# A change to a kernel

A Trainium2 kernel in raw Bass. Each change is traced through the code before it is run; then its result is given, and at the end why.

## The inputs

From the reference program:

~~~python
kernel_name = 'mk_conv_attn_hybrid_d4_conv_nchw512_r4_17e2eb'
~~~

The reference program's inputs, by name, type and shape:

~~~text
x: float32 [2, 128, 32, 32]
L0_conv_bn1_g: float32 [128]
L0_conv_bn1_b: float32 [128]
L0_conv_bn2_g: float32 [128]
L0_conv_bn2_b: float32 [128]
L0_conv_qw: float32 [8, 16, 16]
L0_conv_kw: float32 [8, 16, 16]
L0_conv_vw: float32 [8, 16, 16]
L0_conv_out_w: float32 [128, 128]
L0_conv_out_b: float32 [128]
L0_conv_off_dw_w: float32 [16, 1, 6, 6]
L0_conv_off_dw_b: float32 [16]
L0_conv_off_pw_w: float32 [2, 16]
L0_conv_cpb_w1: float32 [2, 32]
L0_conv_cpb_b1: float32 [32]
L0_conv_cpb_w2: float32 [32, 32]
L0_conv_cpb_b2: float32 [32]
L0_conv_cpb_w3: float32 [32, 1]
L0_conv_cpb_b3: float32 [1]
L0_conv_mlp_w1: float32 [512, 128]
L0_conv_mlp_b1: float32 [512]
L0_conv_mlp_w2: float32 [128, 512]
L0_conv_mlp_b2: float32 [128]
L1_conv_gn_w: float32 [128]
L1_conv_gn_b: float32 [128]
L1_conv_wq: float32 [128, 128]
L1_conv_bq: float32 [128]
L1_conv_wk: float32 [128, 128]
L1_conv_bk: float32 [128]
L1_conv_wv: float32 [128, 128]
L1_conv_bv: float32 [128]
L1_conv_wo: float32 [128, 128]
L1_conv_bo: float32 [128]
L2_attn_W_qkv: float32 [128, 384]
L2_attn_rel_table: float32 [257, 16]
L2_attn_W_out: float32 [128, 128]
L2_attn_b_out: float32 [128]
L2_ffn_W1: float32 [512, 128]
L2_ffn_b1: float32 [512]
L2_ffn_W2: float32 [512, 512]
L2_ffn_b2: float32 [512]
L2_ffn_W3: float32 [128, 512]
L2_ffn_b3: float32 [128]
L3_attn_Wq: float32 [64, 128]
L3_attn_Wk: float32 [64, 128]
L3_attn_Wv: float32 [128, 128]
L3_attn_Wg: float32 [128, 128]
L3_attn_Wgk1: float32 [16, 128]
L3_attn_Wgk2: float32 [64, 16]
L3_attn_bgk2: float32 [64]
L3_attn_g_norm_w: float32 [32]
L3_attn_Wo: float32 [128, 128]
L3_ffn_expert_sel: float32 [32, 128]
L3_ffn_keys: float32 [32, 128, 32]
L3_ffn_values: float32 [32, 32, 128]
~~~

## The kernel

This version passes the check below. Parts that the changes do not touch are left out, as marked.

~~~python
from contextlib import ExitStack
import numpy as np
import concourse.bass as bass
from concourse import mybir
F32 = mybir.dt.float32
I32 = mybir.dt.int32
ALU = mybir.AluOpType
ACT = mybir.ActivationFunctionType
AX = mybir.AxisListType
P = 128
NB = 2
PIX = 1024
T = NB * PIX
CH = 512
# ... lines 15 to 24 left out
    def sem(self, name):
        if name not in self.sems:
            self.sems[name] = self.nc.alloc_semaphore("%s_%d" % (name, self.number))
        return self.sems[name]
# ... lines 29 to 45 left out
        self.eng, self.sem, self.n = eng, sem, 0
# ... lines 47 to 55 left out
class Pack:
    def __init__(self):
        self.parts, self.at, self.n = [], {}, 0
    def add(self, name, a):
# ... lines 60 to 62 left out
        self.at[name] = (self.n, a.shape[0], a.shape[1])
# ... lines 64 to 67 left out
class Weights:
    def __init__(self, tile, at):
        self.tile, self.at = tile, at
    def __getitem__(self, name):
        c, rows, n = self.at[name]
        return self.tile[0:rows, c:c + n]
HEADS = 8
DH = 16
HW = 32
HK = 8
KEYS = HK * HK
# ... lines 79 to 83 left out
HALF = PIX // 2
# ... lines 85 to 91 left out
def l0_pack(w):
# ... lines 93 to 97 left out
    p.add("off_dw_w", np.tile(L("off_dw_w").reshape(DH, TAPS), (HEADS, 1)))
# ... lines 99 to 102 left out
    pw = np.zeros((HEADS, DH, 2, HEADS, 4), np.float32)
# ... lines 104 to 108 left out
    for c in range(2):
        for q in range(PAIRS):
            for g in range(2):
                for half in range(2):
                    for low in range(2):
                        w1[c, :, q, g, half, low, q, low, g, half] = L("cpb_w1")[c]
# ... lines 115 to 127 left out
    p.add("pmask", (rows[:, None] // DH % 2 == np.arange(2)).astype(np.float32))
    p.add("gmask", np.repeat(np.eye(HEADS, dtype=np.float32), DH, axis=0))
# ... lines 130 to 147 left out
WITH_SAMPLE = (2, 1, 2, 1, 1, 1, 1, 1)
# ... lines 149 to 163 left out
def l0_prepare(st, block, X, PS, W, first, rest, KM, VT, Q, A, WORK, NF, x_in, x_dram):
    sb, sem = st.sb, st.sem
# ... lines 166 to 168 left out
    part = lambda at, n: SPARE[:, at:at + n]
# ... lines 170 to 191 left out
    CONV, ZED, GRID_X, GRID_Y, SAMPLE, KVB = 4, 5, 6, 4, 6, 7
# ... lines 193 to 203 left out
    def _(dve):
# ... lines 205 to 246 left out
        got = PS[:, SAMPLE:SAMPLE + NB, 0:P].rearrange("p b (g k) -> p b g k", g=2)
        link(dve.tensor_scalar(kv[:], got[:, :, 0], W["pmask"][:, 0:1], None, ALU.mult))
        dve.scalar_tensor_tensor(kv[:], got[:, :, 1], W["pmask"][:, 1:2], kv[:], ALU.mult, ALU.add).then_inc(sem("kv"), 1)
# ... lines 250 to 255 left out
        for b in range(NB):
            m = bc(W["gmask"], 2, KEYS)
            dve.scalar_tensor_tensor(KM[:, b], bc(PS[:, KVB, b * KEYS:(b + 1) * KEYS], 1, HEADS), DH ** -0.5, m,
# ... lines 259 to 261 left out
    def _(act):
# ... lines 263 to 266 left out
        act.activation(XN[:, PIX:T], X[:, PIX:T], ACT.Identity, bias=W["bn1_b"], scale=s1[:, 0:1]
# ... lines 268 to 274 left out
        act.activation(off[:].rearrange("p b k -> p (b k)"), PS[:, CONV, 0:NB * KEYS], ACT.Gelu,
                       bias=W["off_dw_b"]).then_inc(sem("off"), 1)
# ... lines 277 to 284 left out
        act.activation(hy[:, 0], flat2(PS[:, GRID_X:GRID_X + 2]), ACT.Abs, bias=W["minus_x"]).then_inc(sem("ax"), 1)
        act.wait_ge(sem("ax"), 1)
        act.activation(hx[:], hy[:, 0], ACT.Relu, bias=1.0, scale=-1.0).then_inc(sem("hx"), 1)
# ... lines 288 to 292 left out
        act.activation(mag[:], mag[:], ACT.Ln, bias=1.0).then_inc(sem("logs"), 1)
        act.wait_ge(sem("hx"), 1)
        def hat(c):
            if c >= 2:
                act.wait_ge(sem("wt"), c - 1)
            act.activation(hy[:, c % 2], flat2(PS[:, GRID_Y:GRID_Y + 2]), ACT.Abs, bias=W["minus_y"][:, c:c + 1]
                           ).then_inc(sem("ay"), 1)
            act.wait_ge(sem("ay"), c + 1)
            act.activation(hy[:, c % 2], hy[:, c % 2], ACT.Relu, bias=1.0, scale=-1.0).then_inc(sem("hy"), 1)
        def a_out(u):
# ... lines 303 to 305 left out
            act.activation(A[:, n // 2, (n % 2) * 16:(n % 2) * 16 + 16].rearrange("p u q -> p (u q)"),
                           PS[:, 2 * b], ACT.Identity, bias=W["cpb_b1"]).then_inc(sem("a_act"), 1)
# ... lines 308 to 325 left out
    def _(pe):
# ... lines 327 to 339 left out
        for c in range(2):
            for b in range(NB):
                r = 32 * (NB * c + b)
                ins = pe.matmul(PS[r:r + 32, ZED, 0:KEYS], W["off_pw"][:, 32 * c:32 * c + 32], off[:, b], start=True,
                                stop=True, tile_position=(0, r), skip_group_check=True)
# ... lines 345 to 378 left out
        def sample(c):
            pe.wait_ge(sem("wt"), c + 1)
            for b in range(NB):
                for q in range(PAIRS):
                    r = 32 * q
                    ins = pe.matmul(PS[r:r + 32, SAMPLE + b, 0:P], XT[:, b * 8 + c, r:r + 32],
                                    wt[:, c % 2, b * CH + q * P:b * CH + (q + 1) * P], start=(c == 0), stop=(c == 7),
                                    tile_position=(0, r), skip_group_check=True)
# ... lines 387 to 389 left out
        for c in range(8):
            at = 2 + sum(WITH_SAMPLE[:c])
            for u in range(at, at + WITH_SAMPLE[c]):
# ... lines 393 to 398 left out
        pe.matmul(PS[:, KVB, 0:NB * KEYS], W["kw"], kflat, start=True, stop=True, skip_group_check=True)
        pe.matmul(PS[:, KVB, NB * KEYS:2 * NB * KEYS], W["vw"], kflat, start=True, stop=True, skip_group_check=True
# ... lines 401 to 415 left out
def l0_scores(st, block, PS, W, KM, Q, A, WORK, NF, SALL):
    sb, sem = st.sb, st.sem
# ... lines 418 to 420 left out
    RING = NB * PAIRS * 4 * P
    B = WORK[:, 0:2 * RING].rearrange("p (r n i x) -> p r n i x", r=2, n=NB * PAIRS, i=4)
    at = lambda k, n: WORK[:, RING + k * 2 * HALF:RING + (k + n) * 2 * HALF]
    H2R = at(0, 3).rearrange("p (s j q) -> p s j q", s=3, q=HALF)
    H2M = at(3, 3).rearrange("p (s j q) -> p s j q", s=3, q=HALF)
    H1R = at(6, 6).rearrange("p (s u q) -> p s u q", s=3, q=HALF)
    H1M = at(12, 4).rearrange("p (s u q) -> p s u q", s=2, q=HALF)
# ... lines 428 to 430 left out
    rows = lambda half: slice(16 * half, 16 * half + 16)
# ... lines 432 to 441 left out
    def _(pool):
        for c in range(CYCLES):
            n, half, i = place(c)
# ... lines 445 to 451 left out
            b = B[:, 0, n, i].rearrange("p (u y) -> p u y", y=HW)[:, :, rows(half)]
            pool.tensor_tensor(image(H1R[:, (c + 1) % 3]), bc(a, 2, 16), bc(b, 3, HW), ALU.add).then_inc(sem("added"), 1)
    @block.scalar
    def _(act):
        act.wait_ge(sem("negb2"), 1)
        act.wait_ge(sem("c"), 2)
        act.activation(NEGC[:, :, PAIRS:].rearrange("p j n i y -> p j (n i y)"), PS[:, 4:8], ACT.Identity,
                       bias=negb2[:], scale=-1.0).then_inc(sem("negc_act"), 1)
# ... lines 460 to 465 left out
        def relu2(c, part):
# ... lines 467 to 469 left out
            act.activation(H2R[:, (2 * c + part) % 3], PS[:, RELU:RELU + 2], ACT.Relu,
                           bias=W["cpb_b2"]).then_inc(sem("h2_relu"), 1)
# ... lines 472 to 480 left out
    def _(dve):
# ... lines 482 to 487 left out
        def max1(c):
            if c >= CYCLES:
                return
            n, half, i = place(c)
# ... lines 492 to 499 left out
        def max2(c, part):
            n, half, i = place(c)
# ... lines 502 to 505 left out
            dve.tensor_tensor(image(H2M[:, (2 * c + part) % 3]), image(PS[:, MAX + j:MAX + j + 2]),
                              bc(NEGC[:, j:j + 2, n, i, rows(half)], 3, HW), ALU.max).then_inc(sem("h2_max"), 1)
        def tile_out(h):
            dve.wait_ge(sem("l3_max"), 4 * (h + 1))
            n, half = divmod(h, 2)
            d = bc(D[:, n, rows(half)], 2, HW)
# ... lines 512 to 526 left out
    def _(pe):
# ... lines 528 to 536 left out
        def constants():
            pe.wait_ge(sem("negc_dve"), 1)
            pe.wait_ge(sem("negc_act"), 1)
            for i in range(4):
                for j in range(4):
                    ins = pe.matmul(PS[32 * j:32 * j + 32, ACC, 0:NB * PAIRS * HW],
                                    W["cpb_w3"][:, (2 * i + 1) * HID:(2 * i + 2) * HID], NEGC[:, j, :, i],
                                    start=(i == 0), stop=(i == 3), tile_position=(0, 32 * j), skip_group_check=True)
            ins.then_inc(sem("d"), 1)
        def negb(h):
            n, half = divmod(h, 2)
# ... lines 548 to 550 left out
            for low in range(2):
                k = 2 * q + low
                ins = pe.matmul(PS[:, NEGB, low * 256:low * 256 + 256], W["cpb_w1"][r:r + 32, k * P:(k + 1) * P],
                                NF[r:r + 32].rearrange("p (k y) -> p k y", y=HW)[:, :, rows(half)], start=True,
                                stop=True, tile_position=(r, 0), skip_group_check=True)
# ... lines 556 to 576 left out
        def query_keys(h):
            n, half = divmod(h, 2)
# ... lines 579 to 583 left out
            pe.matmul(PS[:, ACC], KM[:, b, 2 * q:2 * q + 2].rearrange("p g k -> p (g k)"),
                      Q[:, b * PIX + half * HALF:b * PIX + half * HALF + HALF], start=True, stop=False,
                      skip_group_check=True)
        def layer3_relu(c):
# ... lines 588 to 591 left out
            for j in range(4):
                ins = pe.matmul(PS[32 * j:32 * j + 32, ACC], W["cpb_w3"][:, 2 * i * HID:(2 * i + 1) * HID],
                                H2R[:, (2 * c + j // 2) % 3, j % 2], start=False, stop=False,
                                tile_position=(0, 32 * j), skip_group_check=True)
            ins.then_inc(sem("l3_relu"), 1)
        def layer3_max(c):
            i = c % 4
            pe.wait_ge(sem("h2_max"), 2 * (c + 1))
            for j in range(4):
                ins = pe.matmul(PS[32 * j:32 * j + 32, ACC], W["cpb_w3"][:, (2 * i + 1) * HID:(2 * i + 2) * HID],
                                H2M[:, (2 * c + 1 - j // 2) % 3, j % 2], start=False, stop=(i == 3),
                                tile_position=(0, 32 * j), skip_group_check=True)
# ... lines 604 to 624 left out
def l0_attend(nc, X, PS, W, SALL, VT, loads):
    with ExitStack() as ctx:
        st = Stage(nc, ctx)
        sb, sem = st.sb, st.sem
        mx = sb("at_max", [P, 8])
        E = sb("at_e", [P, 3, 8, KEYS])
# ... lines 631 to 640 left out
        def _(pe):
# ... lines 642 to 647 left out
            def back(s):
# ... lines 649 to 651 left out
                for t in range(4):
                    ins = pe.transpose(PS[:, 2 + s % 2, t * P:(t + 1) * P],
                                       E[:, s % 3, 2 * t:2 * t + 2].rearrange("p g k -> p (g k)"), W["ident"])
                ins.then_inc(sem("back"), 1)
            def values(s):
                b, pair, half = s // 8, s // 2 % 4, s % 2
                pe.wait_ge(sem("pt"), s + 1)
                pe.matmul(PS[:, 4 + 2 * b + half], VT[:, b * PAIRS + pair], PT[:, s % 2], start=(pair == 0),
# ... lines 660 to 673 left out
        def _(dve):
            link = Chain(dve, sem("dve_chain"))
            def shift(s):
                dve.wait_ge(sem("turned"), s + 1)
                t = PS[:, s % 2].rearrange("p (g k) -> p g k", k=KEYS)
                link(dve.tensor_reduce(mx[:], t, AX.X, ALU.max))
                if s >= 3:
                    dve.wait_ge(sem("back"), s - 2)
                dve.tensor_tensor(E[:, s % 3], t, bc(mx[:], 2, KEYS), ALU.subtract).then_inc(sem("shifted"), 1)
                dve.wait_ge(sem("shifted"), s + 1)
            def norm(s):
                dve.wait_ge(sem("exp"), s + 1)
                link(dve.tensor_reduce(den[:, s % 2], E[:, s % 3], AX.X, ALU.add))
# ... lines 687 to 699 left out
        def _(pool):
            for s in range(TILES):
                pool.wait_ge(sem("inverse"), s + 1)
                pool.tensor_tensor(E[:, s % 3], E[:, s % 3], bc(rden[:, s % 2], 2, KEYS), ALU.mult
                                   ).then_inc(sem("probs"), 1)
        @block.scalar
        def _(act):
            for s in range(TILES + 1):
                if s < TILES:
                    act.wait_ge(sem("shifted"), s + 1)
                    e = E[:, s % 3].rearrange("p g k -> p (g k)")
                    act.activation(e, e, ACT.Exp).then_inc(sem("exp"), 1)
# ... lines 712 to 719 left out
def l0_mlp(nc, X, PS, W, loads):
    with ExitStack() as ctx:
        st = Stage(nc, ctx)
        sb, sem = st.sb, st.sem
# ... lines 724 to 765 left out
        def _(act):
            for g in range(4 * NCH):
# ... lines 768 to 771 left out
                act.activation(H[:, n % 2, k], PS[:, g % 6], ACT.Gelu, bias=W["mlp_b1"][:, k:k + 1]
# ... lines 773 to 784 left out
def l1_attention(nc, X, PS, W, loads):
    with ExitStack() as ctx:
        st = Stage(nc, ctx)
        sb, sem = st.sb, st.sem
# ... lines 789 to 800 left out
        mx = sb("a1_max", [P, 2])
# ... lines 802 to 804 left out
        E = sb("a1_e", [P, 2, PIX])
# ... lines 806 to 815 left out
        def _(dve):
# ... lines 817 to 846 left out
            def top(s):
                dve.wait_ge(sem("scores"), s + 1)
                if s >= 2:
                    dve.wait_ge(sem("exp"), s - 1)
                v = PS[:, 2 * (s % 2):2 * (s % 2) + 2].rearrange("p a n -> p (a n)")
                link(dve.tensor_reduce(mx[:, s % 2:s % 2 + 1], v, AX.X, ALU.max))
                dve.tensor_scalar(nmx[:, s % 2:s % 2 + 1], mx[:, s % 2:s % 2 + 1], -SCALE, None,
# ... lines 854 to 859 left out
            def output(s):
                dve.wait_ge(sem("exp"), s + 1)
# ... lines 862 to 876 left out
        def _(act):
            act.wait_ge(sem("inverse"), 1)
            act.activation(rstd[:], rstd[:], ACT.Sqrt).then_inc(sem("root"), 1)
            for n in range(NCH):
                act.wait_ge(sem("q"), n + 1)
                act.activation(Qm[:, n * CH:(n + 1) * CH], PS[:, n], ACT.Identity, bias=W["bq"]).then_inc(sem("q_out"), 1)
# ... lines 883 to 886 left out
            def exp(s):
# ... lines 888 to 891 left out
                act.activation(E[:, s % 2], v, ACT.Exp, bias=nmx[:, s % 2:s % 2 + 1], scale=SCALE,
                               accum_out=den[:, s:s + 1]).then_inc(sem("exp"), 1)
# ... lines 894 to 899 left out
            def out(n):
                act.wait_ge(sem("o_turned"), n + 1)
                act.activation(AO[:, n * CH:(n + 1) * CH], PS[:, n], ACT.Identity,
                               bias=W["bv"]).then_inc(sem("ao"), 1)
            for s in range(TILES + 1):
                if s >= 1:
                    back_out(s - 1)
                if s < TILES:
                    exp(s)
# ... lines 909 to 911 left out
        def _(pe):
# ... lines 913 to 929 left out
            def scores(s):
                b = s // ITILES
                if s >= 2:
                    pe.wait_ge(sem("exp"), s - 1)
# ... lines 934 to 938 left out
            def back(s):
                pe.wait_ge(sem("exp"), s + 1)
                for h in range(2):
                    if s >= 1:
                        pe.wait_ge(sem("pt_dve" if h else "pt_act"), s)
                    for j in range(4):
                        t = 4 * h + j
                        ins = pe.transpose(PS[:, 4 + h, j * P:(j + 1) * P], E[:, s % 2, t * P:(t + 1) * P], W["ident"])
# ... lines 947 to 972 left out
def layer_norm(nc, name, X, XN, PS, centre, mean, eps, loads=None):
    with ExitStack() as ctx:
        st = Stage(nc, ctx)
        sb, sem = st.sb, st.sem
# ... lines 977 to 999 left out
        def _(act):
# ... lines 1001 to 1005 left out
            for n in range(NCH):
                act.wait_ge(sem("var"), n + 1)
                act.activation(R[:, n * CH:(n + 1) * CH], PS[:, 4 + n], ACT.Ln, bias=eps).then_inc(sem("log"), 1)
            for n in range(NCH):
                c = slice(n * CH, (n + 1) * CH)
                act.wait_ge(sem("log"), n + 1)
                act.activation(R[:, c], R[:, c], ACT.Exp, scale=-0.5).then_inc(sem("inverse"), 1)
REL = 257
WIN = 3 * P
GT = 4
ROW = 512
def l2a_pack(w):
# ... lines 1018 to 1029 left out
    even = (np.arange(P) // DH % 2 == 0)[:, None]
    p.add("qmask", np.concatenate([even, ~even], axis=1) * np.float32(-float(DH) ** -0.5))
    p.add("pick", np.tile(np.eye(HID, DH + 1, dtype=np.float32), (4, 1)))
    return p
def l2_attention(nc, XN, PS, W, scratch, loads):
    with ExitStack() as ctx:
        st = Stage(nc, ctx)
        sb, sem = st.sb, st.sem
# ... lines 1038 to 1043 left out
        mx = sb("r_max", [P, 2])
        rden = sb("r_rden", [P, NB, ITILES])
        E = sb("r_e", [P, 2, PIX])
        PT = sb("r_pt", [P, 2, ITILES, GT, P])
        OG = sb("r_og", [P, CH])
# ... lines 1049 to 1051 left out
        l2_heads(nc, st, block, PS, W, scratch, Qm, K, VA, RD, band, raw, mx, rden, E, PT, OG, O, loads)
KSLOTS = 12
VROW = HEADS * (DH + 1) + HID - DH - 1
HEAD_ORDER = (0, 2, 1, 3, 4, 6, 5, 7)
BLOCKS = ((0, 1, 2, 3, 4, 5, 6, 7), (0, 1, 2, 3, 4, 5, 6, 7), (1, 2, 3, 0, 4, 5, 6, 7), (2, 3, 4, 0, 1, 5, 6, 7),
# ... lines 1057 to 1062 left out
PROJECTED = ("q", "q", "q", "q") + ("d",) * 8 + ("q", "q", "q", "q") + ("d",) * 8 + ("k", "x") * 4 + ("v",) * 4
ON_ACT = [(g - KSLOT0) // 2 % 2 == (g - KSLOT0) % 2 if kind in "kx" else g % 2 == 0
          for KSLOT0 in (24,) for g, kind in enumerate(PROJECTED)]
def l2_project(nc, st, block, PS, W, XN, Qm, K, VA, RD):
    sem = st.sem
# ... lines 1068 to 1074 left out
    index = lambda g: PROJECTED[:g].count(PROJECTED[g])
    done = lambda g, act: sum(ON_ACT[k] == act for k in range(g + 1))
    def values_place(n):
        va = VA[:, n // 2, 4 * (n % 2):4 * (n % 2) + 4, 0:HEADS * (DH + 1)]
        return va.rearrange("p j (h d) -> p j h d", d=DH + 1)[:, :, :, 0:DH]
    @block.tensor
    def _(pe):
        for g, kind in enumerate(PROJECTED):
# ... lines 1083 to 1085 left out
            bank, n = PS[:, g % BANKS], index(g)
# ... lines 1087 to 1102 left out
                          ).then_inc(sem("made"), 1)
            elif kind == "x":
                a, b = divmod(n, NB)
                for k, at in enumerate(extra(a, b)):
                    ins = pe.matmul(bank[:, k * P:(k + 1) * P], W["wk"][:, a * P:(a + 1) * P], XN[:, at:at + P],
                                    start=True, stop=True)
                ins.then_inc(sem("made"), 1)
            else:
                for j in range(4):
                    t = 4 * n + j
                    ins = pe.matmul(bank[:, j * P:(j + 1) * P], XN[:, t * P:(t + 1) * P], W["wv"], start=True, stop=True)
                ins.then_inc(sem("made"), 1)
        pe.wait_ge(sem("act_out"), done(len(PROJECTED) - 1, True))
        pe.wait_ge(sem("dve_out"), done(len(PROJECTED) - 1, False))
    @block.scalar
    def _(act):
        for g, kind in enumerate(PROJECTED):
            if not ON_ACT[g]:
                continue
            act.wait_ge(sem("made"), g + 1)
            bank, n = PS[:, g % BANKS], index(g)
            if kind == "q":
                b, a, c = QS[n]
                act.activation(Qm[:, a, 0, c * CH:(c + 1) * CH], bank, ACT.Copy, scale=W["qmask"][:, 0:1])
                ins = act.activation(Qm[:, a, 1, c * CH:(c + 1) * CH], bank, ACT.Copy, scale=W["qmask"][:, 1:2])
            elif kind == "d":
                b, t = divmod(n, ITILES)
                ins = act.activation(RD[:, b, t, LEFT:LEFT + REL], bank[:, 0:REL], ACT.Copy)
            elif kind == "k":
                a, b = divmod(n, NB)
                half = 0 if a else 2 * P
                act.activation(flat(K[:, a, b, a:a + 4]), bank, ACT.Copy)
                act.activation(flat(K[:, a, b, 5:9]), bank, ACT.Identity, bias=ends[a])
                ins = act.activation(flat(K[:, a, b, 9:11]), bank[:, half:half + 2 * P], ACT.Identity, bias=ends[1 - a])
            elif kind == "x":
                a, b = divmod(n, NB)
                act.activation(K[:, a, b, 0 if a else 4], bank[:, 0:P], ACT.Copy)
                ins = act.activation(K[:, a, b, 11], bank[:, P:2 * P], ACT.Identity, bias=ends[1 - a])
            else:
                act.wait_ge(sem("va"), 2)
                ins = act.activation(values_place(n), bank.rearrange("p (j h d) -> p j h d", h=HEADS, d=DH), ACT.Copy)
            ins.then_inc(sem("act_out"), 1)
    @block.vector
    def _(dve):
        for g, kind in enumerate(PROJECTED):
            if ON_ACT[g]:
                continue
            dve.wait_ge(sem("made"), g + 1)
            bank, n = PS[:, g % BANKS], index(g)
            if kind == "q":
                b, a, c = QS[n]
                dve.tensor_scalar(Qm[:, a, 0, c * CH:(c + 1) * CH], bank, W["qmask"][:, 0:1], None, ALU.mult)
                ins = dve.tensor_scalar(Qm[:, a, 1, c * CH:(c + 1) * CH], bank, W["qmask"][:, 1:2], None, ALU.mult)
            elif kind == "d":
                b, t = divmod(n, ITILES)
                ins = dve.tensor_copy(RD[:, b, t, LEFT:LEFT + REL], bank[:, 0:REL])
            elif kind == "k":
                a, b = divmod(n, NB)
                half = 0 if a else 2 * P
                dve.tensor_copy(flat(K[:, a, b, a:a + 4]), bank)
                dve.tensor_scalar(flat(K[:, a, b, 5:9]), bank, ends[a], None, ALU.add)
                ins = dve.tensor_scalar(flat(K[:, a, b, 9:11]), bank[:, half:half + 2 * P], ends[1 - a], None, ALU.add)
            elif kind == "x":
                a, b = divmod(n, NB)
                dve.tensor_copy(K[:, a, b, 0 if a else 4], bank[:, 0:P])
                ins = dve.tensor_scalar(K[:, a, b, 11], bank[:, P:2 * P], ends[1 - a], None, ALU.add)
            else:
                dve.wait_ge(sem("va"), 2)
                ins = dve.tensor_copy(values_place(n), bank.rearrange("p (j h d) -> p j h d", h=HEADS, d=DH))
            ins.then_inc(sem("dve_out"), 1)
    @block.gpsimd
    def _(pool):
        pool.memset(RD[:, :, :, ROW - 1:ROW], 0.0).then_inc(sem("tail"), 1)
        pool.memset(VA[:], 0.0).then_inc(sem("va"), 1)
        ones = VA[:, :, :, 0:HEADS * (DH + 1)].rearrange("p b j (h d) -> p (b j) h d", d=DH + 1)[:, :, :, DH:DH + 1]
        pool.wait_ge(sem("va"), 1)
        pool.memset(ones, 1.0).then_inc(sem("va"), 1)
def l2_heads(nc, st, block, PS, W, scratch, Qm, K, VA, RD, band, raw, mx, rden, E, PT, OG, O, loads):
    sem = st.sem
    HB_ALL = HEADS * NB
# ... lines 1183 to 1188 stand in the diff
    def rows(h, a):
        r = 32 * ((h // 2 + 2 * a) % 4)
        return r, slice(r, r + 32)
    def wide(t):
        return PS[:, 2 * (t % 2):2 * (t % 2) + 2].rearrange("p a n -> p (a n)")
    def ends(eng, b, name):
        r = LEFT + REL
        eng.tensor_copy(RD[:, b, :, 0:LEFT], RD[:, b, :, LEFT:LEFT + 1].broadcast_to([P, ITILES, LEFT])
                        ).then_inc(sem(name), 1)
        eng.tensor_copy(RD[:, b, :, r:r + LEFT], RD[:, b, :, r - 1:r].broadcast_to([P, ITILES, LEFT])
                        ).then_inc(sem(name), 1)
    @block.tensor
    def _(pe):
        def distances(out, s, a):
            i, b, t = place(s)
            r, part = rows(head(i), a)
            return pe.matmul(out, Qm[part, a, head(i) % 2, b * PIX + t * P:b * PIX + (t + 1) * P], W["rel"][part],
                             start=True, stop=True, tile_position=(r, 0))
        def scores(s):
# ... lines 1208 to 1214 stand in the diff
                        continue
                    r, at = rows(h, a)
                    slot, n = RUNS[a][t][part]
                    col = part and CH - n * P
                    ins = pe.matmul(PS[:, 2 * (t % 2) + a, col:col + n * P],
                                    Qm[at, a, h % 2, b * PIX + t * P:b * PIX + (t + 1) * P],
                                    K[at, a, b, slot:slot + n].rearrange("p s k -> p (s k)"), start=True, stop=True,
                                    tile_position=(r, 0), skip_group_check=True)
                    if part + 1 == len(RUNS[a][t]):
                        ins.then_inc(sem("scores"), 1)
                if part == 0 and s + FIRST < ALL:
                    if s:
                        pe.wait_ge(sem("rd"), s)
# ... lines 1228 to 1239 stand in the diff
            i, b, t = place(s)
            if part:
# ... lines 1242 to 1248 stand in the diff
                r = 32 * (j % 4)
                ins = pe.matmul(PS[r:r + 32, 7], VA[:, b, j, c:c + HID], PT[:, t // GT, j].rearrange("p t i -> p (t i)"),
# ... lines 1251 to 1263 stand in the diff
                back(s - 1)
            if last(s - 2):
                values(s - 2, 0)
# ... lines 1267 to 1273 stand in the diff
            f, b, t = place(s + FIRST)
            if t == 0:
                act.wait_ge(sem("rd_sent"), (f - 1) * 16)
            act.wait_ge(sem("qr"), s + 1)
            act.activation(RD[:, b, t, LEFT:LEFT + REL], PS[:, 6, 0:REL], ACT.Copy).then_inc(sem("rd"), 1)
        def exp(s):
            t = s % ITILES
# ... lines 1281 to 1288 stand in the diff
            if s // GT >= 2:
                act.wait_ge(sem("valued"), s // GT - 1)
            act.activation(PT[:, t // GT, 0:4, t % GT], PS[:, 4].rearrange("p (j i) -> p j i", i=P),
                           ACT.Copy).then_inc(sem("pt_act"), 1)
# ... lines 1293 to 1299 stand in the diff
                group_out(s - 4)
            if s + FIRST < ALL:
                distances_out(s)
            if 0 <= s - 1 < ALL:
                back_out(s - 1)
            if s < ALL:
                exp(s)
    @block.vector
    def _(dve):
        def top(s):
            i, b, t = place(s)
            dve.wait_ge(sem("scores"), 2 * s + 2)
            v = wide(t)
            one = slice(t % 2, t % 2 + 1)
            lo, hi = FAR[t]
            dve.tensor_reduce(raw[:, one], v[:, lo:hi], AX.X, ALU.min).then_inc(sem("far"), 1)
            if t == 0:
                dve.wait_ge(sem("band_in"), (i + 1) * 16)
            dve.wait_ge(sem("far"), s + 1)
            lo, hi = NEAR[t]
            u = P if t == 0 else 0
            dve.tensor_tensor_reduce(v[:, lo:hi], v[:, lo:hi], band[:, b, t, u:u + hi - lo], 1.0, raw[:, one], ALU.add,
                                     ALU.min, mx[:, one]).then_inc(sem("top"), 1)
        def back_out(s):
            t = s % ITILES
            dve.wait_ge(sem("backs"), 2 * s + 2)
            if s // GT >= 2:
                dve.wait_ge(sem("valued"), s // GT - 1)
            dve.tensor_copy(PT[:, t // GT, 4:8, t % GT], PS[:, 5].rearrange("p (j i) -> p j i", i=P)
                            ).then_inc(sem("pt_dve"), 1)
# ... lines 1330 to 1349 stand in the diff
            if f < NB:
                g = 12 * f + 11
                pool.wait_ge(sem("act_out"), sum(ON_ACT[k] for k in range(g + 1)))
                pool.wait_ge(sem("dve_out"), sum(not ON_ACT[k] for k in range(g + 1)))
            else:
                pool.wait_ge(sem("rd"), (f - NB + 1) * ITILES)
            ends(pool, f % NB, "ends")
    @block.sync
    def _(sp):
        for f in range(HB_ALL):
            b = f % NB
            if f == 0:
                sp.wait_ge(sem("tail"), 1)
            sp.wait_ge(sem("ends"), 2 * f + 2)
            sp.dma_start(scratch[b], RD[:, b]).then_inc(sem("rd_sent"), 16)
            sp.wait_ge(sem("rd_sent"), (f + 1) * 16)
            if f >= NB:
                sp.wait_ge(sem("top"), (f - 1) * ITILES)
            diagonal = bass.AP(tensor=scratch.tensor, offset=b * P * ITILES * ROW + LEFT,
                               ap=[[ITILES * ROW - 1, P], [ROW, ITILES], [1, WIN]])
            sp.dma_start(band[:, b], diagonal).then_inc(sem("band_in"), 16)
        sp.wait_ge(sem("band_in"), HB_ALL * 16)
        loads(sp)
HB = 4
NODES = 32
GUESSES = 8
STEPS_N = PIX - 1
DT = 1.0 / (PIX - 1)
CLOSE = 2.0 ** -18
def integration(nodes, times):
    x = np.cos(np.pi * (np.arange(nodes) + 0.5) / nodes)
    k = np.arange(nodes)
    to_coef = 2.0 / nodes * np.cos(np.outer(k, np.arccos(x)))
    to_coef[0] *= 0.5
    t = lambda z: np.cos(np.outer(np.arange(nodes + 2), np.arccos(np.clip(z, -1.0, 1.0))))
    z = 2.0 * times - 1.0
    tz, t0 = t(z), t(np.array([-1.0]))
    anti = np.zeros((nodes, len(times)))
    for n in range(nodes):
        if n == 0:
            a = lambda v: v[1]
        elif n == 1:
            a = lambda v: v[2] / 4.0
        else:
            a = lambda v, n=n: v[n + 1] / (2.0 * (n + 1)) - v[n - 1] / (2.0 * (n - 1))
        anti[n] = a(tz) - a(t0)
    return (0.5 * to_coef.T @ anti).astype(np.float32)
def l2f_pack(w):
    p = Pack()
    L = lambda n: w["L2_ffn_" + n]
    p.add("w1", L("W1").T)
    p.add("w2", L("W2").T.reshape(HB, P, HB * P).transpose(1, 0, 2))
    p.add("w3", L("W3").T.reshape(HB, P, P).transpose(1, 0, 2))
    p.add("b1", L("b1").reshape(HB, P).T)
    p.add("b2", L("b2").reshape(HB, P).T)
    p.add("b3", L("b3").reshape(P, 1))
    p.add("b3_row", np.tile(L("b3").reshape(1, P), (NB * NODES, 1)))
    x = 0.5 + 0.5 * np.cos(np.pi * (np.arange(NODES) + 0.5) / NODES)
    nodes, row = np.kron(np.eye(NB, dtype=np.float32), integration(NODES, x)), np.zeros((32, 1), np.float32)
    row[0] = 1.0
    p.add("to_nodes", np.tile(nodes, (2, 1)))
    p.add("b2_lift", np.concatenate([np.zeros_like(nodes), row * np.ones((1, NB * NODES), np.float32)]))
    steps = np.tile(integration(NODES, np.arange(PIX) * DT), (NB, 1))
    b2 = np.zeros((32, PIX), np.float32)
    b2[0, :HB * P] = L("b2")
    p.add("to_steps", np.concatenate([steps, b2]))
    p.add("node_times", np.tile(np.tile(x, NB).astype(np.float32), (P, 1)))
    p.add("ident", np.tile(np.eye(NB * NODES, dtype=np.float32), (2, 1)))
    return p
def l2_guess(nc, X, O, PS, W, NORM, Y0, Y):
    with ExitStack() as ctx:
        st = Stage(nc, ctx)
        sb, sem = st.sb, st.sem
        N = NB * NODES
        HALF_H = HB * P // 2
        HEAD = sb("g_head", [P, NB])
        X0 = sb("g_x0", [P, NB])
        C = sb("g_centred", [P, NB])
        SQ = sb("g_square", [P, NB])
        R = sb("g_r", [P, NB])
# ... lines 1430 to 1437 left out
        both = lambda v: v.rearrange("p (b n) -> p b n", b=NB)
# ... lines 1439 to 1477 left out
        def _(act):
            act.wait_ge(sem("var"), 1)
            act.activation(R[:], PS[:, 4, 0:NB], ACT.Sqrt, bias=NORM["eps"]).then_inc(sem("root"), 1)
            for g in range(GUESSES):
                for k in range(HB):
                    act.wait_ge(sem("z1"), g * HB + k + 1)
                    act.activation(H1[:, k], PS[:, FIRST[k], 0:N], ACT.Tanh, bias=W["b1"][:, k:k + 1]
# ... lines 1485 to 1490 left out
            for n in range(1, NCH, 2):
                act.wait_ge(sem("steps"), n + 1)
                act.activation(Y[:, n * CH:(n + 1) * CH], PS[:, STEPS[n]], ACT.Identity, bias=Y0[:, n // 2:n // 2 + 1])
        @block.tensor
        def _(pe):
# ... lines 1496 to 1503 left out
            def output(n, half):
                pe.wait_ge(sem("ao"), n + 1)
                part = slice(half * CH // 2, (half + 1) * CH // 2)
                ins = pe.matmul(PS[:, OUT, part], NORM["w_out"], AO[:, part], start=True, stop=True)
                if half:
# ... lines 1509 to 1520 left out
            for g in range(GUESSES):
# ... lines 1522 to 1525 left out
                for h in range(2):
                    pe.matmul(PS[N * h:N * h + N, 1, 0:HALF_H], W["b2_lift"][N:N + 32],
                              W["to_steps"][N:N + 32, h * HALF_H:(h + 1) * HALF_H], start=True, stop=False,
                              tile_position=(N, N * h), skip_group_check=True)
                for m in range(HB):
                    pe.wait_ge(sem("h1"), g * HB + m + 1)
                    for h in range(2):
                        c = m * HB * P + h * HALF_H
                        ins = pe.matmul(PS[N * h:N * h + N, 1, 0:HALF_H], H1[:, m], W["w2"][:, c:c + HALF_H], start=False,
                                        stop=(m == HB - 1), tile_position=(0, N * h), skip_group_check=True)
                ins.then_inc(sem("z2"), 1)
                last = g == GUESSES - 1
                pe.wait_ge(sem("h2"), g + 1)
                for j in range(2):
                    for h in range(2):
                        half = slice(N * h, N * h + N)
                        ins = pe.matmul(PS[:, 3 + h, j * N:j * N + N], H2[half, j * P:(j + 1) * P],
                                        W["ident" if last else "to_nodes"][half], start=True, stop=True,
# ... lines 1544 to 1549 left out
                for m in range(HB):
                    pe.wait_ge(sem("g_act" if m // 2 else "g_dve"), g + 1)
                    w3 = W["w3"][:, m * P:(m + 1) * P]
                    if last:
# ... lines 1554 to 1570 left out
def l2_sweeps(nc, X, X2, PS, W, Y0, Y, loads):
    with ExitStack() as ctx:
        st = Stage(nc, ctx)
        sb, sem = st.sb, st.sem
        Z = sb("s_z", [P, 2, CH])
        KS = sb("s_k", [P, 2, CH])
        S = sb("s_sum", [P, T])
# ... lines 1578 to 1607 left out
        def _(pe):
# ... lines 1609 to 1613 left out
            with pe.Fori(0, end) as sweep:
                with pe.Fori(0, NB) as b:
                    it = sweep * 2 + b
                    for g, (e, layer, c, k) in enumerate(GR):
                        if g >= 8:
                            before = g - 8
                            if before in acts:
                                pe.wait_ge(sem("tanh"), it * NA + acts.index(before) + 1)
                            else:
                                pe.wait_ge(sem("taken"), it * ND + dves.index(before) + 1)
# ... lines 1624 to 1657 left out
        def _(act):
            end = act.alloc_register("act_end")
            act.reg_mov(end, STEPS_N)
            with act.Fori(0, end) as sweep:
                with act.Fori(0, NB) as b:
                    it = sweep * 2 + b
                    for g in acts:
# ... lines 1665 to 1667 left out
                        bias = W["b1" if layer == 0 else "b2"][:, k:k + 1]
                        act.activation(H[:, c, k], PS[:, g % 8], ACT.Tanh, bias=bias).then_inc(sem("tanh"), 1)
# ... lines 1670 to 1676 left out
        def _(dve):
# ... lines 1678 to 1684 left out
            with dve.Fori(0, end) as sweep:
                for b in range(NB):
                    it = sweep * 2 + b
                    for d, g in enumerate(dves):
                        e, _, c, _ = GR[g]
                        at = it * 2 + c + 1
# ... lines 1691 to 1704 left out
                        else:
# ... lines 1706 to 1717 left out
                            dve.wait_ge(sem("new"), at)
                            dve.tensor_tensor(s, new, y, ALU.subtract).then_inc(sem("moved"), 1)
                            dve.wait_ge(sem("moved"), at)
# ... lines 1721 to 1723 left out
                            else:
# ... lines 1725 to 1727 left out
                                for half in range(2):
                                    ins = dve.tensor_reduce(size[:, b, half:half + 1], chunk(NEW, b, half), AX.X, ALU.max,
# ... lines 1730 to 1781 left out
def l3_gates(nc, PS, W, XN, QE, KE, KD, V, QM, decay):
    with ExitStack() as ctx:
        st = Stage(nc, ctx)
        sb, sem = st.sb, st.sem
# ... lines 1786 to 1797 left out
        def _(pe):
            for k, name in enumerate(("wq", "wk")):
                for h in range(2):
                    for b in range(NB):
                        c = b * PIX + h * CH
                        ins = pe.matmul(PS[GD * b:GD * b + GD, 2 * k + h], W[name], XN[:, c:c + CH], start=True, stop=True,
                                        skip_group_check=True)
# ... lines 1805 to 1809 left out
            for h in range(2):
                for b in range(NB):
                    c = b * PIX + h * CH
                    ins = pe.matmul(PS[GD * b:GD * b + GD, 4 + h], W["wgk2"], low[:, c:c + CH], start=True, stop=True,
                                    skip_group_check=True)
# ... lines 1815 to 1822 left out
        def _(act):
# ... lines 1824 to 1828 left out
            link(act.activation(z[:], PS[:, 4:6].rearrange("p a n -> p (a n)"), ACT.Identity, bias=W["bgk2"]))
            act.sem_inc(sem("z"), 1)
            link(act.activation(mag[:], z[:], ACT.Abs))
            link(act.activation(mag[:], mag[:], ACT.Exp, scale=-1.0))
            act.activation(mag[:], mag[:], ACT.Ln, bias=1.0).then_inc(sem("log"), 1)
# ... lines 1834 to 1837 left out
            act.activation(ex[:, 0], cum[:], ACT.Exp).then_inc(sem("ex"), 1)
            act.activation(ex[:, 1], cum[:], ACT.Exp, scale=-1.0).then_inc(sem("ex"), 1)
            act.activation(decay[:], cum[:, GC - 1::GC], ACT.Exp)
            act.wait_ge(sem("rest"), 1)
            act.activation(ex[:, 2], rest[:], ACT.Exp).then_inc(sem("ex"), 1)
            act.wait_ge(sem("qe"), 1)
            for n in range(NB * GH - 2, NB * GH):
                act.activation(QM[:, n], QE[:], ACT.Copy, scale=W["hmask"][:, n:n + 1])
# ... lines 1846 to 1883 left out
def l3_chunks(nc, PS, W, KE, KD, V, QM, decay, OT):
    with ExitStack() as ctx:
        st = Stage(nc, ctx)
        sb, sem = st.sb, st.sem
        KDM = sb("gb_kdm", [P, 2, CPT, P])
        S = sb("gb_s", [P, PIX // GC + 1, P])
# ... lines 1890 to 1930 left out
        def _(pe):
# ... lines 1932 to 1935 left out
            def key_values(t):
                pe.wait_ge(sem("kdm"), t + 1)
                pe.wait_ge(sem("state"), t * CPT + 1)
                for j in range(CPT):
                    for b in range(NB):
                        ins = pe.matmul(PS[GD * b:GD * b + GD, 2 + j // 4, (j % 4) * P:(j % 4 + 1) * P],
                                        KDM[:, t % 2, j, GD * b:GD * b + GD], V[:, b, t], start=True, stop=True,
                                        skip_group_check=True)
# ... lines 1944 to 1950 left out
            def outputs(t):
                for b in range(NB):
                    pe.wait_ge(sem("am"), NB * t + b + 1)
                    if t >= 1:
                        pe.wait_ge(sem("ot"), NB * (t - 1) + b + 1)
                    for h in range(GH):
                        pe.matmul(PS[GV * h:GV * h + GV, 6 + b, 0:P], V[:, b, t, GV * h:GV * h + GV], AM[:, t % 2, b, h],
                                  start=True, stop=False, skip_group_check=True)
                    pe.wait_ge(sem("state"), (t + 1) * CPT)
                    for j in range(CPT):
                        c = t * P + j * GC
                        for h in range(GH):
                            ins = pe.matmul(PS[GV * h:GV * h + GV, 6 + b, j * GC:(j + 1) * GC],
                                            S[:, t * CPT + j, GV * h:GV * h + GV], QM[:, GH * b + h, c:c + GC],
                                            start=False, stop=(j == CPT - 1), skip_group_check=True)
                    ins.then_inc(sem("outs"), 1)
# ... lines 1967 to 1970 left out
            for t in range(ITILES):
# ... lines 1972 to 1976 left out
                outputs(t)
def l3_gated_output(nc, X, PS, W, XN, OT, loads):
    with ExitStack() as ctx:
        st = Stage(nc, ctx)
        sb, sem = st.sb, st.sem
# ... lines 1982 to 2000 left out
        def _(act):
# ... lines 2002 to 2008 left out
            for n in range(NCH):
                act.wait_ge(sem("ms"), n + 1)
                act.activation(R[:, col(n)], PS[:, 4 + n], ACT.Ln, bias=W["eps"]).then_inc(sem("log"), 1)
            for n in range(NCH):
                act.wait_ge(sem("log"), n + 1)
                act.activation(R[:, col(n)], R[:, col(n)], ACT.Exp, scale=-0.5).then_inc(sem("root"), 1)
# ... lines 2015 to 2044 left out
TT = T // P
def l3f_pack(w):
# ... lines 2047 to 2055 left out
    p.add("index", np.tile(np.arange(EXPERTS, dtype=np.float32), (P, 1)))
    return p
def l3_experts(nc, X, XN, PS, W, out_dram, stored):
    with ExitStack() as ctx:
        st = Stage(nc, ctx)
        sb, sem = st.sb, st.sem
# ... lines 2062 to 2065 left out
        at = sb("ex_at", [P, TT, 8])
# ... lines 2067 to 2076 left out
        def _(pe):
            def select():
                for n in range(NCH):
                    ins = pe.matmul(PS[quarter(n), CHOICE], W["select"], XN[:, n * CH:(n + 1) * CH], start=True, stop=True,
                                    tile_position=(0, 32 * n), skip_group_check=True)
# ... lines 2082 to 2157 left out
        def _(dve):
# ... lines 2159 to 2166 left out
            link(dve.tensor_copy(at[:], which[:]))
            index = bc(W["index"], 1, TT)
            for k in range(2):
                link(dve.tensor_tensor(hit[:, k], index, at[:, :, k:k + 1].broadcast_to([P, TT, EXPERTS]), ALU.is_equal))
# ... lines 2171 to 2181 left out
        def _(sp):
            for n in range(NCH):
                sp.wait_ge(sem("added"), n + 1)
                b, half = divmod(n, 2)
                sp.dma_start(out_dram[b].rearrange("c h w -> c (h w)")[:, half * CH:half * CH + CH],
# ... lines 2187 to 2189 left out
def build(nc, x_dram, packs, offsets, out_dram):
    with ExitStack() as ctx:
        sb = lambda name, shape: ctx.enter_context(nc.sbuf_tensor(name, shape, F32))
        sem = lambda name: ctx.enter_context(nc.semaphore(name))
        X = sb("residual", [P, T])
        PS = ctx.enter_context(nc.psum_tensor("banks", [P, 8, CH], F32))
# ... lines 2196 to 2202 left out
        with ExitStack() as l0:
# ... lines 2204 to 2210 left out
            with ExitStack() as att:
# ... lines 2212 to 2218 left out
                with ExitStack() as sc:
                    WORK = sc.enter_context(nc.sbuf_tensor("l0_work", [P, 20 * 2 * HALF], F32))
# ... lines 2221 to 2250 left out
        W = pack("l2a", l2a)
# ... lines 2252 to 2256 left out
        W = pack("l3a", shared)
        layer_norm(nc, "l3a_norm", X, XN, PS, W["centre"], W["mean"], W["eps"], send_l3f)
        l3_attention(nc, X, XN, PS, W, l3f_ready)
        W = pack("l3f", l2f)
# ... lines 2261 to 2264 left out
def kernel(**inputs):
# ... lines 2266 to 2271 left out
    for name, lay_out in PACKS:
# ... lines 2273 to 2275 left out
        offsets[name] = p.at
# ... lines 2277 to 2279 left out
~~~

## The check

Each version is built for the chip and then run in the instruction-level simulator with its race detector on. The run must end, and the outputs must be finite and agree with the reference within bounds. A version can fail by a data race, a semaphore race, a deadlock, NaN or inf, wrong values, a read of memory that it has not written, or a refusal by the build. The simulator fills memory that was never written with NaN and refuses most reads of bytes that still belong to an earlier tile.

## Change 1, to the kernel above

~~~diff
--- before.py
+++ after.py
@@ -1183,6 +1183,7 @@
     ALL = HB_ALL * ITILES
     FIRST = NB * ITILES
     LEFT = P - 1
+    PICKED = 384
     place = lambda s: (s // ITILES, s // ITILES % NB, s % ITILES)
     head = lambda i: HEAD_ORDER[i // NB]
     last = lambda s: 0 <= s < ALL and s % GT == GT - 1
@@ -1208,7 +1209,7 @@
             i, b, t = place(s)
             h = head(i)
             if s >= 2:
-                pe.wait_ge(sem("exp"), s - 1)
+                pe.wait_ge(sem("exp"), 2 * (s - 1))
             for part in range(2):
                 for a in range(2):
                     if part == len(RUNS[a][t]):
@@ -1228,12 +1229,13 @@
                     distances(PS[:, 6, 0:REL], s + FIRST, 0).then_inc(sem("qr"), 1)
         def back(s):
             i, b, t = place(s)
-            pe.wait_ge(sem("exp"), s + 1)
             for h in range(2):
+                at = [BLOCKS[t].index(4 * h + j) for j in range(4)]
+                pe.wait_ge(sem("exp"), 2 * s + 1 + (max(at) >= 4))
                 if s:
                     pe.wait_ge(sem("pt_dve" if h else "pt_act"), s)
                 for j in range(4):
-                    c = BLOCKS[t].index(4 * h + j) * P
+                    c = at[j] * P
                     ins = pe.transpose(PS[:, 4 + h, j * P:(j + 1) * P], E[:, t % 2, c:c + P], W["ident"])
                 ins.then_inc(sem("backs"), 1)
         def values(s, part):
@@ -1242,7 +1244,7 @@
                 pe.wait_ge(sem("pt_dve"), s + 1)
             else:
                 if s // GT:
-                    pe.wait_ge(sem("o_out"), s // GT)
+                    pe.wait_ge(sem("og"), s // GT)
                 pe.wait_ge(sem("pt_act"), s + 1)
             c = head(i) * (DH + 1)
             for j in range(4 * part, 4 * part + 4):
@@ -1251,13 +1253,16 @@
                                 start=(j < 4), stop=(j >= 4), tile_position=(0, r), skip_group_check=True)
             if part:
                 ins.then_inc(sem("valued"), 1)
-        def pick(s):
-            pe.wait_ge(sem("og"), s // GT + 1)
-            for q in range(GT):
-                ins = pe.matmul(PS[:, 7, q * (DH + 1):(q + 1) * (DH + 1)], OG[:, q * P:(q + 1) * P], W["pick"], start=True,
-                                stop=True, skip_group_check=True)
+        def pick(s, half):
+            if half == 0:
+                pe.wait_ge(sem("og"), s // GT + 1)
+                if s // GT:
+                    pe.wait_ge(sem("o_out"), s // GT)
+            for q in (2 * half, 2 * half + 1):
+                ins = pe.matmul(PS[:, 6, PICKED + q * (DH + 1):PICKED + (q + 1) * (DH + 1)], OG[:, q * P:(q + 1) * P],
+                                W["pick"], start=True, stop=True, skip_group_check=True)
             ins.then_inc(sem("picked"), 1)
-        for s in range(ALL + 4):
+        for s in range(ALL + 5):
             if s < ALL:
                 scores(s)
             if 0 <= s - 1 < ALL:
@@ -1267,7 +1272,9 @@
             if last(s - 3):
                 values(s - 3, 1)
             if last(s - 4):
-                pick(s - 4)
+                pick(s - 4, 0)
+            if last(s - 5):
+                pick(s - 5, 1)
     @block.scalar
     def _(act):
         def distances_out(s):
@@ -1281,8 +1288,9 @@
             act.wait_ge(sem("top"), s + 1)
             if s >= 2:
                 act.wait_ge(sem("backs"), 2 * s - 2)
-            act.activation(E[:, t % 2], wide(t), ACT.Exp, bias=mx[:, t % 2:t % 2 + 1], scale=-1.0
-                           ).then_inc(sem("exp"), 1)
+            for a in range(2):
+                act.activation(E[:, t % 2, a * CH:(a + 1) * CH], PS[:, 2 * (t % 2) + a], ACT.Exp,
+                               bias=mx[:, t % 2:t % 2 + 1], scale=-1.0).then_inc(sem("exp"), 1)
         def back_out(s):
             t = s % ITILES
             act.wait_ge(sem("backs"), 2 * s + 1)
@@ -1293,7 +1301,7 @@
         def group_out(s):
             act.wait_ge(sem("valued"), s // GT + 1)
             if s // GT:
-                act.wait_ge(sem("picked"), s // GT)
+                act.wait_ge(sem("picked"), 2 * (s // GT))
             act.activation(OG[:], PS[:, 7], ACT.Copy).then_inc(sem("og"), 1)
         for s in range(ALL + 5):
             if last(s - 4):
@@ -1330,20 +1338,20 @@
         def outputs(s):
             i, b, t = place(s)
             g = slice(t + 1 - GT, t + 1)
-            dve.wait_ge(sem("picked"), s // GT + 1)
-            got = PS[:, 7, 0:GT * (DH + 1)].rearrange("p (t d) -> p t d", d=DH + 1)
+            dve.wait_ge(sem("picked"), 2 * (s // GT) + 2)
+            got = PS[:, 6, PICKED:PICKED + GT * (DH + 1)].rearrange("p (t d) -> p t d", d=DH + 1)
             dve.reciprocal(rden[:, b, g], got[:, :, DH]).then_inc(sem("inverse"), 1)
             dve.wait_ge(sem("inverse"), s // GT + 1)
             c = head(i) * DH
             dve.tensor_tensor(O[:, b * ITILES + t + 1 - GT:b * ITILES + t + 1, c:c + DH], got[:, :, 0:DH],
                               bc(rden[:, b, g], 2, DH), ALU.mult).then_inc(sem("o_out"), 1)
-        for s in range(ALL + 6):
+        for s in range(ALL + 7):
             if 0 <= s - 2 < ALL:
                 back_out(s - 2)
             if s < ALL:
                 top(s)
-            if last(s - 5):
-                outputs(s - 5)
+            if last(s - 6):
+                outputs(s - 6)
     @block.gpsimd
     def _(pool):
         for f in range(HB_ALL):
~~~

### Trace

1. Hunks in order.
- `PICKED = 384`: a column offset in PSUM bank 6.
- `scores`: the `exp` wait becomes `2 * (s - 1)`; banks 0 to 3.
- `back`: the `exp` wait moves into the `h` loop as `2 * s + 1 + (max(at) >= 4)`; `E`, banks 4 and 5.
- `values` part 0: waits on `og` instead of `o_out`; bank 7.
- `pick(s, half)`: two halves, output moved from bank 7 to `PS[:, 6, 384:452]`, a new `o_out` wait, `picked` incremented twice a group; PE loop to `ALL + 5`.
- PE loop: `pick(s - 4, 0)` and `pick(s - 5, 1)`.
- ACT `exp`: two activations of 512 columns, `exp` incremented twice a step.
- `group_out`: waits `picked >= 2 * (s // GT)`.
- DVE `outputs`: waits `picked >= 2g + 2`, reads bank 6, runs at trip s + 6; loop to `ALL + 7`.

2. Constants. `HB_ALL` = 16. The `ITILES` line is left out; `"d" * 8` per batch and PIX / P give 8. So `ALL` = 128, `FIRST` = 16, GT = 4, 32 groups. Group g ends at s = 4g + 3.

3. The `exp` counts. After `exp(s)` half a the count is 2s + 1 + a. `scores(2)` waits for 2, both halves of `exp(0)`, which read banks 0 and 1 that `scores(2)` overwrites. `scores(127)` waits for 252, the end of `exp(125)`, same parity. In `back(s)`, t = 0 gives `at` = [0,1,2,3] for h = 0, wait 2s + 1, columns 0:512, written by half 0. For t = 2, `BLOCKS` = (1,2,3,0,4,...) gives `at` = [3,0,1,2], again half 0. For t = 3, (2,3,4,0,1,5,6,7) gives [3,4,0,1], max 4, wait 2s + 2. h = 1 there gives [2,5,6,7], wait 2s + 2. The rows for t of 4 and above are left out, but the formula follows `at` for any row. The overwrite of `E[:, t % 2]` stays behind `backs >= 2s - 2`, both halves of `back(s - 2)`. These waits match their producers.

4. Bank 7. `values(g, 0)` overwrites it with `start=True` after `og >= g`, the increment on `group_out(g - 1)`'s copy out of bank 7. That copy is now the bank's only reader, since `pick` and `outputs` have left it. `group_out(g)` waits `valued >= g + 1`, and `picked >= 2g` covers both halves of `pick(g - 1)` reading `OG`. Closed by those lines.

5. Shape and first write in bank 6. Columns are 384 + 17q to 384 + 17(q + 1), ending at 452 of 512; distances use 0:257. `W["pick"]` is [128, 17], the `OG` slice is [128, 128], the output [128, 17] fp32. Each matmul has `start=True, stop=True`; nothing accumulates in bank 6, so cleared written-bits leave data alone. `outputs(g)` reads 384:452 after `picked >= 2g + 2`, when all four q are written. `pick(g, 0)` waits `o_out >= g` before overwriting. The bytes themselves are ordered.

6. Who else is in bank 6? The printed accesses in `l2_heads`:
- PE `distances(PS[:, 6, 0:REL], s + FIRST, 0)` in `scores(s)`, after `rd >= s`, for s < 112.
- ACT `distances_out(s)` reads `PS[:, 6, 0:REL]` after `qr >= s + 1`, then increments `rd`.
- PE `pick` writes 384:452 (new).
- DVE `outputs` reads 384:452 (new).

All cover 128 partitions, so all four quadrants. The Trainium skill, page "PSUM — Partial Sum Buffer", states that two different engines in one bank and quadrant at once collide even at disjoint columns, read against read included, and that PSUM must be guarded by bank rather than by address. The question is whether the new accesses are ordered against the old ones.

7. `pick(3, 0)` against `distances_out(7)`. PE trip 7 runs `scores(7)` (distances written, `qr` = 8), `back(6)`, then `pick(3, 0)`. ACT trip 7 runs `group_out(3)` (`og` = 1), then `distances_out(7)`, which reads bank 6. PE's waits before `pick(3, 0)` in that trip are `exp >= 12` (ACT trip 5), `rd >= 7` (that is `distances_out(6)`), `exp >= 13` or 14 (ACT trip 6), `pt_act >= 6` (ACT trip 6), `pt_dve >= 6`, and `og >= 1`. Every ACT increment named comes before `distances_out(7)` on the ACT queue. In the other direction, `distances_out(7)` waits for `qr >= 8` only (t = 23 % 8 = 7, no `rd_sent` wait); `qr` = 8 sits on a matmul earlier than the pick. Neither waits on the other. Both are released by the end of `group_out(3)`: ACT moves to its next instruction as PE's `og` wait clears. A TensorE write and a ScalarE read of bank 6 are unordered.

8. `pick(3, 1)`, PE trip 8, after `scores(8)` (`qr` = 9) and `back(7)`. `back(7)` waits `exp >= 15` and `pt_act >= 7`, both ACT trip 7. `distances_out(8)` belongs to ACT trip 8 and waits `qr >= 9` and `rd_sent >= 32` (f = 3, t = 0). Half 1 has no wait of its own. The same unordered pair appears again.

9. `outputs(3)`, DVE trip 9, after `top(9)`, which waited `scores >= 20`. Its reads of bank 6 wait for `picked >= 2` and `inverse >= 1`. ACT's `distances_out(9)` waits `qr >= 10` only; ACT's latest DVE wait is `top >= 9` in `exp(8)`, earlier than `outputs(3)`. So a VectorE read and a ScalarE read of bank 6 are unordered. PE trip 10 writes distances after `exp >= 18` and `rd >= 10`; `exp(9)` is not required, and no `o_out` wait stands there, so that write is also unordered against `outputs(3)`. A middle group repeats this: `pick(63, 0)` at trip 67 against `distances_out(67)`. From trip 112 the distances stop, so the last groups, such as `pick(127, ·)` at trips 131 and 132, are clear.

10. Deadlock. `pick(7, 0)` at PE trip 11 waits `o_out >= 1`, from DVE trip 9, which needs `scores >= 20` (PE trip 9) and `picked >= 2` (PE trip 8). `group_out(7)` at ACT trip 11 needs `picked >= 2` and `valued >= 2` (PE trip 10). `values(7, 0)` at PE trip 9 needs `og >= 1` (ACT trip 7). All point backwards. Loop ends: `pick(127, 1)` at trip 132 < 133, `outputs(127)` at trip 133 < 135. Each changed semaphore has one incrementing engine.

11. Weighing. Counts, shapes, first writes and loop ends hold; no cycle and no semaphore race was found. Bank 6 now has three engines with missing orderings, first at trip 7, where `pick(3, 0)` and `distances_out(7)` start from the same event, and again in every group up to trip 111. The missing order is present on every schedule. The columns are disjoint, so the remaining doubt is whether the detector tracks PSUM by bank; the Trainium skill does not say. The forecast is a PSUM bank conflict reported as a data race.

Verdict before the run: it fails with a data race (chance of passing: 12 in 100).

### Result

The version failed with a data race.

~~~text
PsumBankConflict: PSUM bank conflict (core 0): PE WRITE(banks) and the earlier Activation READ(banks) both use PSUM bank 6, partitions 0-31, and nothing orders them: the earlier instruction is Activation instruction #466 and engine PE is only synchronized with Activation instructions through #465.
Prior Instruction I-9933 : ACT Activation wait:S[qr_5]>=8 out=[dt.float32@r_rd_set+3711:[[8192, 128], [1, 257]]] in=[dt.float32@banks_set+3072:[[4096, 128], [1, 257]], 0, 1, 0] func=ActivationFunctionType.Copy  update:S[rd_5]++1
Current Instruction I-7174 :  PE Matmult wait:S[og_5]>=1 out=[dt.float32@banks_set+3456:[[4096, 128], [1, 17]]] in=[dt.float32@pack_l2a_set+1413:[[1430, 128], [1, 17]], dt.float32@r_og_set:[[512, 128], [1, 128]]] start_tensor_calc=True stop_tensor_calc=True tile_size=(128, 128) tile_position=(0, 0) 
~~~

## Trying a fix

Step 7 found this: PE's first `pick` matmul (I-7174, after `og` >= 1) against Activation #466, `distances_out(7)` (I-9933, `qr` >= 8), in bank 6. This repair orders by bank both pick halves after `rd`, and the `outputs` reads of step 9 before later distances.

~~~diff
--- before.py
+++ after.py
@@ -1227,4 +1227,6 @@
                     if s:
                         pe.wait_ge(sem("rd"), s)
+                    if last(s - 6):
+                        pe.wait_ge(sem("o_out"), (s - 6) // GT + 1)
                     distances(PS[:, 6, 0:REL], s + FIRST, 0).then_inc(sem("qr"), 1)
         def back(s):
@@ -1259,4 +1261,5 @@
                 if s // GT:
                     pe.wait_ge(sem("o_out"), s // GT)
+            pe.wait_ge(sem("rd"), min(s + 5 + half, ALL - FIRST))
             for q in (2 * half, 2 * half + 1):
                 ins = pe.matmul(PS[:, 6, PICKED + q * (DH + 1):PICKED + (q + 1) * (DH + 1)], OG[:, q * P:(q + 1) * P],
@@ -1349,8 +1352,8 @@
             if 0 <= s - 2 < ALL:
                 back_out(s - 2)
+            if last(s - 6):
+                outputs(s - 6)
             if s < ALL:
                 top(s)
-            if last(s - 6):
-                outputs(s - 6)
     @block.gpsimd
     def _(pool):
~~~

Picks at trips 4g + 7 and 4g + 8 now follow `distances_out` of the same trip; `min` stops at 112, the last `rd`. Distances at trip 4g + 9 follow `outputs` through `o_out` >= g + 1, and ACT follows through `qr`. The new risk is a cycle: `top(4g + 9)` needs scores that stand behind the new PE wait, so `outputs` moves ahead of `top`. Its `picked` count comes from trip 4g + 8. A pass is likely. Chance of passing: 90 in 100.

The patched version passed the check.

The run confirms the patch, which was not run on a chip. It cures the fault and keeps the split halves and `PICKED`. It gives up overlap: both halves of `pick` wait for `rd`, and one distance matmul in each of the first 26 groups waits for `o_out`. No run tested `outputs` ahead of `top` alone; the forecast's "`top(4g + 9)` needs scores that stand behind the new PE wait" rests on the left-out `RUNS`.

## Why change 1 failed

The Trainium skill, page "PSUM — Partial Sum Buffer", gives the rule: two engines in one bank and quadrant at the same time collide even at different addresses. It says the chip raises `PSUM_COLLISION` and readers mostly get wrong data when the accesses overlap, so a chip is exposed too (not run). Before the change bank 6 held, in `l2_heads`, distances alone, ordered by `rd` and `qr`; `og`, `picked` and `o_out` ordered `pick` and `outputs` in bank 7. None of these waits orders `pick` against `distances_out` of the same trip.

The trace in hindsight. The forecast before the first run was right, and step 7 decided it. The result settles the doubt in step 11: the detector reports by bank, at disjoint columns. The failing run did not reach the pairs of steps 8 and 9; the patched version orders them too, and no run tested them apart. Step 2 inferred `ITILES` = 8, since its own line is left out, and step 3 relied on the formula for unprinted `BLOCKS` rows; the patched version keeps that split of `exp` and passed.

To carry over. When an access moves into spare columns of a PSUM bank already in use, list every engine that touches that bank in the same 32-partition quadrants and find the waits, direct or through other engines, that order each cross-engine pair; disjoint columns do not separate them.
